# A change to a kernel

A Trainium2 kernel in Tile. Each change is traced through the code before it is run; then its result is given, and at the end why.

## The inputs

From the reference program:

~~~python
kernel_name = 'mk_recurrent_d1_jaxref_r2_9564ea'
_drawn_inputs = setup_inputs
def setup_inputs(seed: int=0):
    np.random.seed(seed)
    _w = jnp.asarray
    def _L0_attn_setup():
        import jax, jax.numpy as jnp
        import numpy as np
        D_MODEL = 1024
        N_HEADS = 16
        HEAD_DIM = D_MODEL // N_HEADS
        SCALE = HEAD_DIM ** (-0.5)
        key = jax.random.key(seed)
        ks = jax.random.split(key, 9)
        B, L, D = (4, 2048, D_MODEL)
        s = 1.0 / np.sqrt(D)
        inp = {'x': jax.random.normal(ks[0], (B, L, D), dtype=jnp.float32)}
        inp['Wq'] = jax.random.normal(ks[1], (D, D), dtype=jnp.float32) * s
        inp['bq'] = jnp.zeros((D,), dtype=jnp.float32)
        inp['Wk'] = jax.random.normal(ks[2], (D, D), dtype=jnp.float32) * s
        inp['bk'] = jnp.zeros((D,), dtype=jnp.float32)
        inp['Wv'] = jax.random.normal(ks[3], (D, D), dtype=jnp.float32) * s
        inp['bv'] = jnp.zeros((D,), dtype=jnp.float32)
        inp['Wo'] = jax.random.normal(ks[4], (D, D), dtype=jnp.float32) * s
        inp['bo'] = jnp.zeros((D,), dtype=jnp.float32)
        return inp
    _L0_attn_in = _L0_attn_setup()
    def _L0_ffn_setup():
        import jax, jax.numpy as jnp
        import numpy as np
        E = 8
        K = 2
        CAP = 256
        H = 1024
        F = 4096
        key = jax.random.key(seed)
        ks = jax.random.split(key, 6)
        inp = {'hidden_states': jax.random.normal(ks[0], (2, 512, H), jnp.float32), 'router_w': jax.random.normal(ks[1], (E, H), jnp.float32) * (0.01 / np.sqrt(H)), 'w1': jax.random.normal(ks[2], (F, H), jnp.float32) * (1.0 / np.sqrt(H)), 'b1': jax.random.normal(ks[3], (F,), jnp.float32) * 0.01, 'w2': jax.random.normal(ks[4], (H, F), jnp.float32) * (1.0 / np.sqrt(F)), 'b2': jax.random.normal(ks[5], (H,), jnp.float32) * 0.01}
        return inp
    _L0_ffn_in = _L0_ffn_setup()
    _d = {'L0_attn_x': _L0_attn_in['x'], 'L0_attn_Wq': _L0_attn_in['Wq'], 'L0_attn_bq': _L0_attn_in['bq'], 'L0_attn_Wk': _L0_attn_in['Wk'], 'L0_attn_bk': _L0_attn_in['bk'], 'L0_attn_Wv': _L0_attn_in['Wv'], 'L0_attn_bv': _L0_attn_in['bv'], 'L0_attn_Wo': _L0_attn_in['Wo'], 'L0_attn_bo': _L0_attn_in['bo'], 'L0_ffn_router_w': _L0_ffn_in['router_w'], 'L0_ffn_w1': _L0_ffn_in['w1'], 'L0_ffn_b1': _L0_ffn_in['b1'], 'L0_ffn_w2': _L0_ffn_in['w2'], 'L0_ffn_b2': _L0_ffn_in['b2']}
    _x0 = _d['L0_attn_x']
    _d['L0_attn_x'] = jax.random.normal(jax.random.fold_in(jax.random.key(seed), 1), (4, 1024, 1024), dtype=_x0.dtype)
    del _x0
    return _d
def setup_inputs(seed=0):
    import zlib
    import numpy as np
    out = dict(_drawn_inputs(seed))
    spreads = {'L0_attn_bq': (0.0, 0.432),
     'L0_attn_bk': (0.0, 0.333),
     'L0_attn_bv': (0.0, 0.1),
     'L0_attn_bo': (0.0, 2.0)}
    factors = {'L0_ffn_b1': 8.0, 'L0_ffn_b2': 8.0}
    for name, (base, spread) in spreads.items():
        noise = np.random.default_rng([zlib.crc32(name.encode()), seed]).standard_normal(out[name].shape)
        drawn = base * np.exp(spread * noise) if base else spread * noise
        out[name] = jnp.asarray(drawn.astype(out[name].dtype))
    for name, factor in factors.items():
        out[name] = (out[name] * factor).astype(out[name].dtype)
    return out
~~~

## The kernel

This version passes the check below. Parts that the changes do not touch are left out, as marked.

~~~python
from contextlib import ExitStack
import concourse.bass as bass
import concourse.tile as tile
from concourse import mybir
from concourse._compat import with_exitstack
from concourse.masks import make_identity, make_upper_triangular
F32 = mybir.dt.float32
F32R = mybir.dt.float32r
BF16 = mybir.dt.bfloat16
I32 = mybir.dt.int32
AF = mybir.ActivationFunctionType
ALU = mybir.AluOpType
AX = mybir.AxisListType
PSUM = bass.MemoryType.PSUM
DRAM = bass.MemoryType.DRAM
P = 128
NT = 4096
D = 1024
NF = 4096
NE = 8
CAP = 256
NSEL = NE * CAP
HEAD = NSEL + CAP
L = 1024
BT = 512
NJ = BT // P
DC = D // P
NQ = 4
SQ = 32
NA = P // SQ
FQ = D // NA
NB = BT // SQ
KC = 2
NK = DC // KC
NC = NT // P
EPS = 1e-5
NXIN = 4
TP = 2 * BT
NP = NSEL // TP
AHEAD = 3
# ... lines 41 to 57 left out
):
    nc = tc.nc
    cp = ctx.enter_context(tc.tile_pool(name="const", bufs=1))
    dp = ctx.enter_context(tc.tile_pool(name="dp", bufs=1, space=DRAM))
    big = ctx.enter_context(tc.tile_pool(name="big", bufs=2))
    early = ctx.enter_context(tc.tile_pool(name="early", bufs=1))
    ht = early.tile([P, 4, BT], F32, name="ht")
    first = ctx.enter_context(ExitStack())
    gone = ctx.enter_context(ExitStack())
    kp = first.enter_context(tc.tile_pool(name="kp", bufs=1))
    wp = first.enter_context(tc.tile_pool(name="wp", bufs=AHEAD))
    tp = first.enter_context(tc.tile_pool(name="tp", bufs=2))
    xp = gone.enter_context(tc.tile_pool(name="xp", bufs=2, side="right"))
    wrp = gone.enter_context(tc.tile_pool(name="wrp", bufs=AHEAD, side="right"))
    trp = first.enter_context(tc.tile_pool(name="trp", bufs=2, space=PSUM))
    mmp = first.enter_context(tc.tile_pool(name="mmp", bufs=4, space=PSUM))
    xnd = dp.tile([nt, D], F32, name="xnd")
    kvs = dp.tile([nt, D], F32, name="kvs")
    lst = dp.tile([nt, 2], I32, name="lst")
    xtd = [dp.tile([7 * 2 * P, 4 * BT], F32, name=f"xtd_{p}") for p in range(NP)]
    ident = kp.tile([P, P], F32, name="ident")
    make_identity(nc, ident)
    tri = kp.tile([P, P], BF16, name="tri")
    make_upper_triangular(nc, tri, val=1.0, diag=True)
    ones_b = kp.tile([P, P], BF16, name="ones_b")
    nc.gpsimd.memset(ones_b, 1.0)
    ones = kp.tile([P, BT], F32, name="ones")
    nc.gpsimd.memset(ones, 1.0)
    mhalf = kp.tile([P, 1], F32, name="mhalf")
    nc.gpsimd.memset(mhalf, -0.5)
    acol = cp.tile([P, 1], F32, name="acol")
    for a in range(NA):
        nc.gpsimd.memset(acol[a * SQ : (a + 1) * SQ], float(a))
    ssum = kp.tile([2 * NE, NE], F32, name="ssum")
# ... lines 92 to 94 left out
    x0 = big.tile([P, 2, NJ, D], F32, tag="xt", name="x0")
    for j in range(NJ):
        nc.sync.dma_start(x0[:, 0, j], x[j * P : (j + 1) * P, :])
    lg = kp.tile([P, NE, NC], F32, name="lg")
    carry = kp.tile([P, 6 * DC], F32, name="carry")[:, :DC]
    def load_piece(src, n):
        wr = wrp.tile([P, DC, P], F32, tag="wr", name=f"wr_{n}")
        nc.sync.dma_start(wr, src)
        return wr
    def split_piece(pool, wr, n):
        ws = pool.tile([P, 2, DC, P], F32R, tag="ws", name=f"ws_{n}")
        split((ws[:, 0], ws[:, 1]), wr)
        return ws
    class Stream:
        def __init__(self, pool, ahead, srcs, name):
            self.pool, self.ahead, self.srcs, self.name = pool, ahead, srcs, name
            self.loaded, self.split, self.used = [], [], 0
        def load(self, upto):
            while len(self.loaded) < min(upto, len(self.srcs)):
                n = f"{self.name}{len(self.loaded)}"
                self.loaded.append(load_piece(self.srcs[len(self.loaded)], n))
        def prepare(self, upto):
            while len(self.split) < min(upto, len(self.srcs)):
                j = len(self.split)
                self.load(j + 1)
                self.split.append(split_piece(self.pool, self.loaded[j], f"{self.name}{j}"))
        def next(self, ahead=None):
            i = self.used
            self.used += 1
            self.prepare(i + (ahead or self.ahead))
            self.load(i + 2 * self.ahead - 1)
            return self.split[i]
    def products(ps, ws, mv, c0=0, c1=BT):
        for k in range(DC):
            nc.tensor.matmul(ps, ws[:, 0, k], mv[:, 0, k, c0:c1], start=k == 0, stop=False)
            nc.tensor.matmul(ps, ws[:, 0, k], mv[:, 1, k, c0:c1], start=False, stop=False)
            nc.tensor.matmul(ps, ws[:, 1, k], mv[:, 0, k, c0:c1], start=False, stop=k == DC - 1)
    def split(dst, src):
        nc.scalar.copy(dst[0], src)
        nc.vector.tensor_tensor(dst[1], src, dst[0].bitcast(F32), ALU.subtract)
    def apart(ins, group):
        tc.declare_no_dep(ins.ins, group=group, reason="rows of their own")
        tc.add_to_no_dep_group(group, ins.ins)
    tasks = []
    def put(items, at=0, every=1):
        for i, stages in enumerate(items):
            for k, stage in enumerate(stages, at + i * every):
                while len(tasks) <= k:
                    tasks.append([])
                if stage:
                    tasks[k].append(stage)
    def step():
        if tasks:
            for t in tasks.pop(0):
                t()
    def finish():
        while tasks:
            step()
    def moments(xin, n):
        st = tp.tile([P, 2, 6], F32, tag="st", name=f"st_{n}")
        for h in range(2):
            nc.vector.bn_stats(st[:, h], xin[:, h * 512 : (h + 1) * 512])
        mv = tp.tile([P, 2], F32, tag="mv", bufs=3, name=f"mv_{n}")
        nc.vector.bn_aggr(mv, st)
        ve = tp.tile([P, 1], F32, tag="ve", bufs=3, name=f"ve_{n}")
        nc.vector.tensor_scalar(ve, mv[:, 1:2], EPS, None, ALU.add)
        r = tp.tile([P, 1], F32, tag="r", bufs=3, name=f"r_{n}")
        nc.gpsimd.tensor_tensor(r, ve, mhalf, ALU.pow)
        return mv, ve, r
    def normed(xin, mv, ve, r, n, xn=None):
        t = tp.tile([P, 1], F32, tag="nt", name=f"nt_{n}")
        nc.vector.scalar_tensor_tensor(t, r, r, ve, ALU.mult, ALU.mult)
        nc.vector.tensor_scalar(t, t, -0.5, 1.5, ALU.mult, ALU.add)
        nc.vector.tensor_tensor(r, r, t, ALU.mult)
        if xn is None:
            xn = xp.tile([P, D], F32, tag="xn", name=f"xn_{n}")
        nc.vector.tensor_scalar(xn, xin, mv[:, 0:1], r, ALU.subtract, ALU.mult)
        return xn
    def by_quarter(rows_ap, r0, n, c0=0, w=FQ):
        return [
            rows_ap[r0 : r0 + n * SQ, a * FQ + c0 : a * FQ + c0 + w].rearrange(
                "(b j) f -> j b f", j=SQ
            )
            for a in range(NA)
        ]
    def part_of(t, a):
        return t[a * SQ : (a + 1) * SQ]
    in_order = [False]
    def in_turn(ins):
        if not in_order[0]:
            tc.keep_in_program_order(ins)
    def turned(dst, g):
        t = nc.vector.transpose(
            dst.rearrange("p c (b j) -> p b c j", j=SQ),
            g.rearrange("p (b c i) -> p b c i", b=NA, i=SQ),
        )
        in_turn(t)
    def columns(xt, c0, c1):
        w = xt.shape[-1]
        return slice(c0 % w, c0 % w + c1 - c0)
    def into_xt(xt, j, pt):
        cols = columns(xt, j * P, (j + 1) * P)
        split((xt[:, 0, :, cols], xt[:, 1, :, cols]), pt)
    def turn_rows(xt, j, g, n):
        pt = trp.tile([P, DC, P], F32, tag="tr", name=f"pt_{n}")
        turned(pt, g)
        into_xt(xt, j, pt)
    def by_chunk(t, order):
        return t.rearrange(f"p ({order} i) -> p a c i", a=NA, c=DC)
    def first_items(xt):
        def item(j):
            t = {}
            xj, nj = x0[:, 0, j], x0[:, 1, j]
            def stats():
                t["m"] = moments(xj, f"0_{j}")
            def turn():
                pt = trp.tile([P, DC, P], F32, tag="tr", name=f"pt_0_{j}")
                for c in range(DC):
                    nc.tensor.transpose(pt[:, c], nj[:, c * P : (c + 1) * P], ident)
                into_xt(xt, j, pt)
            def norm():
                normed(by_chunk(xj, "a c"), *t["m"], f"0_{j}", by_chunk(nj, "c a"))
            return stats, norm, turn
        return [item(j) for j in range(NJ)]
    def prep_item(xt, b, j, store):
# ... lines 220 to 222 left out
        def rows_in():
            t["x"] = xp.tile([P, D], F32, tag="xin", bufs=NXIN, name=f"xin_{n}")
            nc.sync.dma_start(t["x"], x[r0 : r0 + P, :])
        def stats():
            if store:
                nc.sync.dma_start(out[r0 : r0 + P, :], t["x"])
            t["m"] = moments(t["x"], n)
        def norm():
            t["n"] = normed(t["x"], *t["m"], n)
        def norm_out():
            nc.sync.dma_start(xnd[r0 : r0 + P, :], t["n"])
        def norm_in():
            g = xp.tile([P, D], F32, tag="xin", bufs=NXIN, name=f"xg_{n}")
            for a, src in enumerate(by_quarter(xnd, r0, NA)):
                nc.sync.dma_start(part_of(g, a).rearrange("p (b f) -> p b f", b=NA), src)
            t["g"] = g
# ... lines 239 to 242 left out
    def router(xt, b, j0, j1):
        w = (j1 - j0) * P
        cols = columns(xt, j0 * P, j1 * P)
        pl = mmp.tile([P, BT], F32, tag="mm", name=f"pl_{b}_{j0}")[:, :w]
# ... lines 247 to 252 left out
        lt = tp.tile([2 * NE, BT], F32, tag="t512", bufs=5, name=f"lt_{b}_{j0}")
        nc.scalar.copy(lt[:, :w], pl[: 2 * NE])
        def total():
            pr = mmp.tile([P, NJ, NE], F32, tag="mm", name=f"pr_{b}_{j0}")
            for j in range(j1 - j0):
                nc.tensor.matmul(pr[:, j], lt[:, j * P : (j + 1) * P], ssum, start=True, stop=True)
            nc.vector.tensor_copy(
                lg[:, :, b * NJ + j0 : b * NJ + j1],
                pr[:, : j1 - j0].rearrange("p j e -> p e j"),
            )
        return total
    def router_item(xt, b, j0=0, j1=NJ):
        t = {}
        def logits():
            t["total"] = router(xt, b, j0, j1)
        return [logits, lambda: t["total"]()]
    def put_block(xt, b, at, j0=0, j1=NJ, store=True):
        for j, k in zip(range(j0, j1), at):
            put([prep_item(xt, b, j, store)], k)
        put([router_item(xt, b, j0, j1)], at[j1 - j0 - 1] + 8)
    def elu1(ps, bcol, n, w):
        kb = tp.tile([P, BT], F32, tag="t512", bufs=5, name=f"kb_{n}")[:, :w]
        nc.scalar.activation(kb, ps, AF.Identity, bias=bcol)
        ex = tp.tile([P, BT], F32, tag="t512", bufs=5, name=f"ex_{n}")[:, :w]
        nc.vector.tensor_scalar(ex, kb, 0.0, None, ALU.min)
        nc.scalar.activation(ex, ex, AF.Exp)
        step()
        nc.vector.scalar_tensor_tensor(kb, kb, 1.0, ex, ALU.add, ALU.max)
        return kb
    stores = []
    def store_sums(**queue):
        while stores:
            stores.pop(0)(**queue)
    class Part:
        def __init__(self, xt, b, c0=0, c1=BT):
            self.xt, self.b, self.c0, self.c1 = xt, b, c0, c1
            self.w, self.r0 = c1 - c0, b * BT + c0
            self.x0 = columns(xt, c0, c1).start
            self.nb = self.w // SQ
        def chunk(self, e):
            self.n = f"{self.b}_{self.c0}_{e}"
            self.ps = [
                mmp.tile([P, BT], F32, tag="mm", name=f"p{a}_{self.n}")[:, : self.w]
                for a in "kv"
            ]
        def products(self, i, ws, c0=0, c1=None):
            c1 = self.w if c1 is None else c1
            products(self.ps[i][:, c0:c1], ws, self.xt, self.x0 + c0, self.x0 + c1)
        def keys(self, e):
            self.ph = elu1(self.ps[0], bk[:, e : e + 1], self.n, self.w)
        def sums(self, e, end=False):
# ... lines 304 to 307 left out
            ks = tp.tile([P, BT], F32, tag="t512", bufs=5, name=f"ks_{self.n}")[:, :w]
# ... lines 309 to 314 left out
            if c == 0:
                tag, bufs, nb = ("ke", 1, self.nb) if end else ("kr", 2, NB)
                self.rows = kq.tile(
# ... lines 318 to 322 left out
            if c == DC // 2 - 1:
                def store(t=self.rows[:, : self.nb], queue=nc.scalar):
                    for a, dst in enumerate(by_quarter(kvs, r0, self.nb, h * FQ // 2, FQ // 2)):
                        queue.dma_start(dst, part_of(t, a).rearrange("p b c i -> p b (c i)"))
# ... lines 327 to 357 left out
    def routing(rp, ncol):
        def t3(name, dt=F32):
            return rp.tile([P, NE, ncol], dt, name=f"{name}_{ncol}")
        def t2(name, dt=F32):
            return rp.tile([P, ncol], dt, name=f"{name}_{ncol}")
        def over_e(a):
            return a.rearrange("p e c -> p c e")
        def wide(a):
            return a.unsqueeze(1).to_broadcast([P, NE, ncol])
# ... lines 367 to 372 left out
        oh = rp.tile([P, NE, 2, ncol], BF16, name=f"oh_{ncol}")
        ohf = oh.rearrange("p e k c -> p (e k c)")
        keep_on = rp.tile([P, NE, 2 * ncol], F32, name=f"keep_on_{ncol}")
        rank = t3("rank")
        work = rp.tile([P, NE, 2, ncol], F32, name=f"work_{ncol}")
        row = rp.tile([P, ncol, 2], I32, name=f"row_{ncol}")
        slot = t2("slot", I32)
        def constants():
            nc.gpsimd.iota(
                rank, pattern=[[-1, NE], [0, ncol]], base=NE, channel_multiplier=0,
                allow_small_or_imprecise_dtypes=True,
            )
            nc.gpsimd.iota(tid_i, pattern=[[P, ncol]], base=0, channel_multiplier=1)
            nc.gpsimd.tensor_copy(tid, tid_i)
            nc.gpsimd.memset(keep_on, 1.0)
            nc.gpsimd.memset(keep_on[:, :, 0:1], 0.0)
# ... lines 389 to 409 left out
        def places():
            pp = mmp.tile([P, 512], F32, tag="mm", name=f"pp_{ncol}")[:, :w]
            nc.tensor.matmul(pp, tri, ohf, start=True, stop=True)
            pa = mmp.tile([P, 512], F32, tag="mm", name=f"pa_{ncol}")[:, :w]
            nc.tensor.matmul(pa, ones_b, ohf, start=True, stop=True)
            cnt = rp.tile([P, NE], F32, name=f"cnt_{ncol}")
# ... lines 416 to 419 left out
            inc = rp.tile([P, w], F32, name=f"inc_{ncol}")
# ... lines 421 to 435 left out
        def slots():
            p2 = mmp.tile([P, 2, ncol], F32, tag="mm", name=f"p2_{ncol}")
# ... lines 438 to 449 left out
        def scatters():
            for c in range(ncol):
                apart(
                    nc.gpsimd.indirect_dma_start(
                        out=lst,
                        out_offset=bass.IndirectOffsetOnAxis(ap=slot[:, c : c + 1], axis=0),
                        in_=row[:, c],
                        in_offset=None,
                    ),
                    f"lst{ncol}",
                )
        return [constants, best, places, slots, scatters]
    def new_xt(n):
        return big.tile([P, 2, DC, BT], F32R, tag="xt", name=f"xt_{n}")
    class Slots:
        def __init__(self, s):
            self.s = s
            self.it = cp.tile([P, NJ, 2], I32, name=f"it_{s}")
            self.half = cp.tile([P, 2, NJ], I32, name=f"half_{s}")
            self.raw = cp.tile([P, NB, 1], I32, name=f"raw_{s}")
            self.at = cp.tile([P, NB, 1], I32, name=f"at_{s}")
            self.eighth = cp.tile([P, 2, NB], I32, name=f"eighth_{s}")
        def places(self):
            rows_ap = lst[self.s * BT : (self.s + 1) * BT, :]
            for a in range(NA):
                in_turn(
                    nc.gpsimd.dma_start(
                        part_of(self.raw, a),
                        rows_ap[:, 0:1].rearrange("(b j) w -> j b w", j=SQ),
                    )
                )
            in_turn(
                nc.gpsimd.tensor_scalar(self.at, self.raw, float(NA), acol, ALU.mult, ALU.add)
            )
        def load(self):
            rows_ap = lst[self.s * BT : (self.s + 1) * BT, :]
            in_turn(nc.gpsimd.dma_start(self.it, rows_ap.rearrange("(j p) w -> p j w", p=P)))
            for h in range(2):
                nc.gpsimd.tensor_scalar(
                    self.eighth[:, h], self.at[:, :, 0], 2.0, float(h), ALU.mult, ALU.add
                )
                nc.gpsimd.tensor_scalar(
                    self.half[:, h], self.it[:, :, 0], 2.0, float(h), ALU.mult, ALU.add
                )
        def weight(self, j):
            return self.it.bitcast(F32)[:, j, 1:2]
        def quarters(self, g, src, j):
            for b in range(NA):
                gather(
                    g[:, b * FQ : (b + 1) * FQ],
                    src.rearrange("n (a f) -> (n a) f", a=NA),
                    self.at[:, j * NA + b],
                )
        def eighths(self, g, src, h, j):
            for b in range(NA):
                gather(
                    g[:, b * P : (b + 1) * P],
                    src.rearrange("n (a h f) -> (n a h) f", a=NA, h=2),
                    self.eighth[:, h, j * NA + b : j * NA + b + 1],
                )
    def gather(dst, src, idx):
        in_turn(
            nc.gpsimd.indirect_dma_start(
                out=dst,
                out_offset=None,
                in_=src,
                in_offset=bass.IndirectOffsetOnAxis(ap=idx, axis=0),
            )
        )
# ... lines 519 to 521 left out
            def fetch():
                for i in range(2):
                    g[i] = buf(f"g{p}_{j}_{i}")
                    slots[2 * p + i].quarters(g[i], xnd, j)
            def turn():
                for i in range(2):
                    r = buf(f"x{p}_{j}_{i}")
                    turned(r.rearrange("p (c t) -> p c t", c=DC), g[i])
                    v[0, i], v[1, i] = r[:, :BT], r[:, BT:]
            def out_of(i, src):
                o = buf(f"o{p}_{j}_{i}")
                oh = o.bitcast(F32R).rearrange("p (u h k t) -> h p u k t", u=2, h=2, k=2)
                split((oh[0], oh[1]), src.rearrange("p (u k t) -> p u k t", u=2, k=2))
                dst = xtd[p].rearrange("(i u p) (s t) -> i u p s t", i=7, u=2, s=4)[i - 1]
                for u, ou in enumerate(o.rearrange("p (u s t) -> u p s t", u=2, s=4)):
                    nc.gpsimd.dma_start(dst[u, :, :, j * P : (j + 1) * P], ou)
            def plain():
                out_of(1, v[0, 0])
                out_of(2, v[1, 0])
            def sums():
                t = buf(f"t{p}_{j}")
                v["t1"], v["t2"] = t[:, :BT], t[:, BT:]
                nc.vector.tensor_tensor(v["t1"], v[0, 1], v[0, 0], ALU.subtract)
                nc.vector.tensor_tensor(v["t2"], v[1, 1], v["t1"], ALU.subtract)
                out_of(6, v["t2"])
            def sums2():
                nc.vector.tensor_tensor(v[0, 1], v[1, 1], v[0, 1], ALU.subtract)
                nc.vector.tensor_tensor(v[1, 0], v[1, 0], v["t2"], ALU.subtract)
                out_of(7, v[0, 1])
                out_of(5, v["t1"])
            def rest():
                out_of(4, v[1, 0])
                out_of(3, v[1, 1])
            return fetch, turn, plain, sums, sums2, rest
        return [item(j) for j in range(NJ)]
    def kv_srcs(blocks):
        return [w[e] for _ in range(blocks) for e in range(DC) for w in (wk, wv)]
# ... lines 559 to 561 left out
    stream = Stream(wp, AHEAD, srcs, "w")
    stream.load(2)
    bs = cp.tile([P, 3 * DC + NF // P], F32, name="bs")
    nc.sync.dma_start(bs, bias)
    bq, bk, bv = (bs[:, i * DC : (i + 1) * DC] for i in range(3))
    b1 = bs[:, 3 * DC :]
    rw_raw = kp.tile([P, DC, NE], F32, name="rw_raw")
    nc.sync.dma_start(rw_raw, rw)
    rws = kp.tile([P, DC, 2 * NE], F32R, name="rws")
    def store_x0():
        for j in range(NJ):
            nc.sync.dma_start(out[j * P : (j + 1) * P, :], x0[:, 0, j])
    def store_n0(j):
        xn = xp.tile([P, D], F32, tag="xn", name=f"n0_{j}")
        nc.vector.tensor_copy(by_chunk(xn, "a c"), by_chunk(x0[:, 1, j], "c a"))
        nc.sync.dma_start(xnd[j * P : (j + 1) * P, :], xn)
    order = {mybir.EngineType.PE, mybir.EngineType.DVE, mybir.EngineType.Activation}
    kq = first.enter_context(tc.tile_pool(name="kq", bufs=2))
    slots = [Slots(s) for s in range(NSEL // BT)]
    def chosen_items():
        def item(i, j):
            g = xp.tile([P, D], F32, tag="xin", bufs=NXIN, name=f"gx_{i}_{j}")
            def turn():
                turned(
                    work[:, 2 * i : 2 * i + 2, :, j * P : (j + 1) * P].rearrange(
                        "p h c t -> p (h c) t"
                    ),
                    g,
                )
            slots[i].quarters(g, xnd, j)
            return turn
        return [lambda i=i, j=j: item(i, j) for i in range(2) for j in range(NJ)]
    def chosen_sums():
        nc.vector.tensor_tensor(work[:, 2], work[:, 3], work[:, 2], ALU.subtract)
        nc.vector.tensor_tensor(ht, work[:, 2], work[:, 0], ALU.add)
    def left_quarter(dst, src, i, j):
        nc.sync.dma_start(
            dst.rearrange("p m (k f) -> p m k f", k=4),
            src[4 * i : 4 * i + 4, :, 4 * j : 4 * j + 4].rearrange("m p k f -> p m k f"),
        )
    later = {}
    uid = [0]
    def name(n):
        uid[0] += 1
        return f"{n}_{uid[0]}"
    class Unit:
        def __init__(self, side, i):
            pool = later["fu" if (i + 1) % 3 < 2 else "fp"]
            self.t = pool.tile(
                [P, 2, 2 * BT], F32R, tag=f"{side}{(i + 1) % 3}", name=name(side)
            )
        def cast(self, src):
            self.src = src
            shape = dict(a=src.shape[1])
            self.parts = [self.t[:, h].rearrange("p (a f) -> p a f", **shape) for h in range(2)]
            nc.scalar.copy(self.parts[0], src)
        def low(self):
            nc.vector.tensor_tensor(
                self.parts[1], self.src, self.parts[0].bitcast(F32), ALU.subtract
            )
    def by_chunks(t):
        return [t[:, 2 * u : 2 * u + 2] for u in range(2)]
    def by_blocks(t):
        return [t[:, :, u * 2 * P : (u + 1) * 2 * P] for u in range(2)]
    raw = [early.tile([P, 4, BT], F32, name=f"raw_{i}") for i in range(2)]
    begun = {"a": [], "b": []}
    def room_for_units():
        gone.close()
        later["fu"] = ctx.enter_context(
            tc.tile_pool(name="fu", bufs=1, side="right", reuse_waits="tile")
        )
    def first_units():
        for side, parts in (("a", by_blocks(raw[0])), ("b", by_chunks(work[:, 0]))):
            for u in range(2):
                begun[side].append(Unit(side, 2 + u))
                begun[side][u].cast(parts[u])
        for u in range(2):
            for side in "ab":
                begun[side][u].low()
    with tc.manual_schedule(engines=order), tc.tile_pool(name="rp", bufs=1) as rp:
        xt = new_xt("0")
# ... lines 643 to 649 left out
        def router_weights():
            split((rws[:, :, 0:NE], rws[:, :, NE : 2 * NE]), rw_raw)
        xh = None
        for b in range(nhead):
# ... lines 654 to 658 left out
            if b < nhead - 1:
                nxt = new_xt(f"{b + 1}")
                put_block(nxt, b + 1, (0, 1, 2, 4) if b == nhead - 2 else (0, 2, 4, 6))
            if b == nhead - 3 and chead:
                xh = kp.tile([P, 2, DC, BT // 2], F32R, name="xh")
# ... lines 664 to 670 left out
            if b == nhead - 1:
# ... lines 672 to 679 left out
                work = big.tile([P, 4, NK, BT], F32, tag="xt", name="work")
# ... lines 681 to 683 left out
                for at in (16, 18, 19, 20, 22, 23, 25, 26):
                    put([[lambda: turns.pop(0)()]], at=at // half)
                put([[chosen_sums]], at=27 // half)
                put([[sl.places] for sl in slots[2:]], at=28 // half)
                put([[sl.load] for sl in slots], at=28 // half)
                put([[lambda i=i: left_quarter(raw[i], w1, i, 0)] for i in range(2)])
            kv_block(parts, stream, list(turn[2:]) if b == 0 else [], b == nhead - 1)
            if b < nhead - 1:
                xt = nxt
        finish()
    store_sums(queue=nc.gpsimd)
    first.close()
    sp = ctx.enter_context(tc.tile_pool(name="sp", bufs=9, reuse_waits="tile"))
    sp.tile([P, 2 * P], F32, tag="room", bufs=1, name="room")
    fp = ctx.enter_context(tc.tile_pool(name="fp", bufs=1, reuse_waits="tile"))
    later["fp"] = fp
    fps = ctx.enter_context(tc.tile_pool(name="fps", bufs=2, space=PSUM, reuse_waits="tile"))
    bq1, nbq = (cp.tile([P, DC], F32, name=n) for n in ("bq1", "nbq"))
    nc.gpsimd.tensor_scalar(bq1, bq, 1.0, None, ALU.add)
    nc.gpsimd.tensor_scalar(nbq, bq, -1.0, None, ALU.mult)
    PHASES = ("load", "pre", "cast0", "evac", "low0", "add", "cast1", "low1", "post", "raw")
    hooks = {}
    plan = []
    def on(n, phase, f):
        hooks.setdefault((n, phase), []).append(f)
    def quarter(n, pool=fp):
        return pool.tile([P, 4, BT], F32, name=n)
    raw += [quarter(f"raw_{i}") for i in range(2, 5)]
    hid = big.tile([P, 4, NK, BT], F32, tag="xt", name="hid")
    hq = {(i, j): hid[:, 2 * i + j] for i in range(2) for j in range(2)}
    hq["t"] = ht
    yq = {(i, j): work[:, 2 * i + j] for i in range(2) for j in range(2)}
    yq[0] = quarter("y0")
    def small(n):
        return sp.tile([P, D], F32, tag="s4", name=name(n))
    def sub(dst, a, b):
        nc.vector.tensor_tensor(dst, a, b, ALU.subtract)
    def plus(dst, a, b):
        nc.vector.tensor_tensor(dst, a, b, ALU.add)
    def whole(t):
        return t.rearrange("p a f -> p (a f)")
    def of_chunks(t):
        v = t.rearrange("p h (k f) -> p h k f", k=2)
        return lambda h, k, m: v[:, h, k, m * P : (m + 1) * P]
    def of_blocks(t):
        v = t.rearrange("p h (m k f) -> p h m k f", m=4, k=2)
        return lambda h, k, m: v[:, h, m, k]
    def all_chunks(t):
        v = t.rearrange("p h (k f) -> p h k f", k=2)
        return lambda h, k: v[:, h, k]
    def built(n, side, src, halves, view):
        units = plan_at(n)[side]
        plan_at(n)[side + "view"] = view
        if n == 1:
            units.update(enumerate(begun[side]))
            return
        for u in range(2):
            def cast(u=u):
                x = Unit(side, 2 * n + u)
                x.cast(halves(src())[u])
                units[u] = x
            on(n - 1, f"cast{u}", cast)
            on(n - 1, f"low{u}", lambda u=u: units[u].low())
    def fetched(n, p, i):
        units = plan_at(n)["b"]
        def load():
            src = tokens(p, i)
            for u in range(2):
                x = units[u] = Unit("b", 2 * n + u)
                nc.sync.dma_start(flat(x), src[u])
        on(n - 1, "load", load)
        plan_at(n)["bview"] = all_chunks
    def tokens(p, i):
        return xtd[p].rearrange("(i u p) f -> i u p f", i=7, u=2)[i - 1]
    def flat(x):
        return x.t.bitcast(F32).rearrange("p h f -> p (h f)")
    def plan_at(n):
        while len(plan) < n:
            plan.append({"a": {}, "b": {}})
        return plan[n - 1]
    def multiply(n):
        s = plan_at(n)
        if s["first"]:
            s["ps"][0] = fps.tile([P, 4, BT], F32, tag="ps", bufs=2, name=name("ps"))
        ps = s["ps"][0]
# ... lines 769 to 771 left out
        for u, m in order_of:
            a, b = s["aview"](s["a"][u].t), s["bview"](s["b"][u].t)
            for k in range(2):
                for i, (h, l) in enumerate(((0, 0), (0, 1), (1, 0))):
                    nc.tensor.matmul(
                        ps[:, m],
# ... lines 778 to 783 left out
    ROWS = (1, 6, 2, 7, 5, 4, 3)
    COLS = (1, 2, 6, 5, 7, 3, 4)
    def chains(n0, order, groups):
        where = {i: [None] for g in groups for i in g[:1]}
        for g in groups:
            for i in g:
                k = order.index(i)
                plan_at(n0 + 1 + k).update(first=i == g[0], ps=where[g[0]])
    def left_weights(n0, src, view=None):
        q = dict(zip(((0, 0), (1, 0), (1, 1), "t", (0, 1)), raw))
        raw[:] = (q[k] for k in ((0, 0), "t", (1, 0), (1, 1), (0, 1)))
        def load(*keys):
            for key in keys:
                left_quarter(q[key], src, *key)
        if n0:
            on(n0 - 4, "raw", lambda: load((0, 0)))
            on(n0 - 3, "raw", lambda: load((1, 0)))
        on(max(n0 - 2, -1), "raw", lambda: load((1, 1)))
        on(n0 - 1, "raw", lambda: load((0, 1)))
        on(n0, "add", lambda: sub(q["t"], q[0, 0], q[1, 0]))
        on(n0 + 1, "pre", lambda: plus(q[1, 0], q[1, 0], q[1, 1]))
        on(n0 + 1, "pre", lambda: sub(q[0, 0], q[1, 0], q[0, 0]))
        on(n0 + 3, "add", lambda: sub(q[0, 1], q[0, 1], q[0, 0]))
        for k, key in enumerate(((0, 0), (0, 0), (0, 1), "t", (1, 0), (1, 1), (0, 1))):
            built(n0 + 1 + k, "a", lambda key=key: q[key], by_blocks, of_blocks)
    def right_weights(n0, src, ahead=0):
        q = dict(zip(((0, 0), (0, 1), (1, 1), "t", (1, 0)), raw))
        raw[:] = (q[k] for k in ("t", (0, 1), (0, 0), (1, 1), (1, 0)))
        def load(*keys):
            for i, j in keys:
                nc.sync.dma_start(
                    q[i, j].rearrange("p (a k) f -> p a (k f)", a=2),
                    src[j, 2 * i : 2 * i + 2].rearrange("a p k f -> p a (k f)"),
                )
        on(n0 - 4, "raw", lambda: load((0, 0), (0, 1)))
        on(n0 - 3, "raw", lambda: load((1, 1)))
        on(n0 - 1, "raw", lambda: load((1, 0)))
        def t1():
            sub(q["t"], q[0, 1], q[0, 0])
            sub(q[0, 1], q[1, 1], q[0, 1])
        on(n0 - 1 - ahead, "post" if ahead else "add", t1)
        on(n0, "post", lambda: sub(q[0, 0], q[1, 1], q["t"]))
        on(n0 + 5, "add", lambda: sub(q[1, 0], q[1, 0], q[0, 0]))
        for k, key in enumerate(((0, 0), (1, 0), (0, 0), "t", (0, 1), (1, 1), (1, 0))):
            built(n0 + 1 + k, "b", lambda key=key: q[key], by_chunks, all_chunks)
    def left_tokens(n0, h):
        on(n0 + 1, "post", lambda: plus(h["t"], h[0, 1], h[1, 1]))
        on(n0 + 2, "pre", lambda: sub(h[0, 1], h[0, 0], h[0, 1]))
        on(n0 + 2, "pre", lambda: sub(h[0, 0], h["t"], h[0, 0]))
        on(n0 + 4, "add", lambda: sub(h[1, 0], h[1, 0], h[0, 0]))
        for k, key in enumerate(((0, 0), (1, 0), (0, 0), "t", (0, 1), (1, 0), (1, 1))):
            built(n0 + 1 + k, "a", lambda key=key: h[key], by_chunks, of_chunks)
    def right_tokens(n0, p):
        if n0:
            for k, i in enumerate(ROWS):
                fetched(n0 + 1 + k, p, i)
            return
        x = {(i, j): work[:, 2 * j + i] for i in range(2) for j in range(2)}
        t2 = hq["t"]
        on(1, "add", lambda: sub(x[0, 0], x[1, 1], t2))
        on(3, "add", lambda: sub(x[1, 0], x[1, 0], t2))
        keys = {1: (0, 0), 2: (1, 0), 3: (1, 1), 4: (1, 0), 5: (0, 0), 7: (0, 1)}
        for k, i in enumerate(ROWS):
            built(1 + k, "b", lambda i=i: t2 if i == 6 else x[keys[i]], by_chunks, all_chunks)
            def keep(k=k, i=i):
                for u in range(2):
                    nc.sync.dma_start(tokens(p, i)[u], flat(plan_at(1 + k)["b"][u]))
            on(k + 1, "raw", keep)
    def features(n0, p, src, act, then=None):
        h = dict(hq)
        left_weights(n0, src)
        right_tokens(n0, p)
        chains(n0, ROWS, ((1, 2), (6, 7, 4), (5, 3)))
        ps = {k: plan_at(n0 + k)["ps"] for k in range(1, 8)}
        def e1():
            nc.scalar.copy(whole(h[1, 0]), whole(ps[1][0]))
        def more(k, key, base):
            plus(h[key], ps[k][0], h[base])
        def c11():
            act(h[0, 0], ps[3][0], 0, 0)
        def last(k, key, base):
            more(k, key, base)
            act(h[key], h[key], *key)
        if then:
            for k, key, src in (
                (4, (0, 0), ps[3]), (6, (1, 1), None), (7, (1, 0), None), (8, (0, 1), None)
            ):
                on(
                    n0 + k, "add" if src else "post",
                    lambda key=key, src=src: then(h[key], src[0] if src else h[key], *key),
                )
        on(n0 + 2, "evac", e1)
        on(n0 + 3, "evac", lambda: more(2, (0, 1), (1, 0)))
        on(n0 + 4, "evac", c11)
        on(n0 + 5, "evac", lambda: more(4, (1, 1), (1, 0)))
        on(n0 + 6, "evac", lambda: last(5, (1, 1), (1, 1)))
        on(n0 + 7, "evac", lambda: last(6, (1, 0), (1, 0)))
        on(n0 + 8, "evac", lambda: last(7, (0, 1), (0, 1)))
        return h
    def over_blocks(row):
        return row.unsqueeze(1).to_broadcast([P, 4, BT])
    def hidden(n0, p, s):
        def act(dst, src, i, j):
            for m in range(4):
                fc = s * DC + i * 4 + m
                nc.scalar.activation(dst[:, m], src[:, m], AF.Gelu, bias=b1[:, fc : fc + 1])
        return features(n0, p, w1[s * DC : (s + 1) * DC], act)
    def outputs(n0, h, src, ahead=0):
        left_tokens(n0, h)
        right_weights(n0, src, ahead)
        chains(n0, COLS, ((1,), (2,), (6, 7, 4), (5, 3)))
        return {k: plan_at(n0 + k)["ps"] for k in range(1, 8)}
    def ffn_out(n0, h, s, y):
        ps = outputs(n0, h, w2[s])
        new = list(yq) if s == 0 else []
        def first(k, key, j):
            new.remove(key)
            if j is None:
                nc.scalar.copy(whole(y[key]), whole(ps[k][0]))
            else:
                plus(y[key], ps[k][0], over_blocks(y["b"][:, j * BT : (j + 1) * BT]))
        def add(k, key, j):
            if key in new:
                first(k, key, j)
            else:
                plus(y[key], ps[k][0], y[key])
        if s == 0:
            def row():
                y["b"] = small("b2")
                nc.gpsimd.dma_start(y["b"], rows[0:1, :].broadcast_to([P, D]))
            on(n0, "load", row)
        for k, key, j in (
            (1, 0, None), (2, (0, 0), 0), (3, (0, 1), 1), (4, (1, 1), 1), (5, (1, 1), 1),
            (6, (0, 1), 1), (7, (1, 0), 0),
        ):
            on(n0 + k + 1, "evac", lambda k=k, key=key, j=j: add(k, key, j))
    def queries(n0, p):
        kvt = {}
        def fetch(i, j):
            g = kvt["g", i, j] = [small("gk") for _ in range(2)]
            for jj in range(4):
                slots[2 * p + j].eighths(
                    g[jj // 2][:, jj % 2 * BT : (jj % 2 + 1) * BT], kvs, i, jj
                )
        def turn(i, j):
            t = kvt[i, j] = []
            for half in range(2):
                t.append(small("kv"))
                for jj in range(2):
                    turned(
                        t[half].rearrange("p (c f) -> p c f", c=4)[:, :, jj * P : (jj + 1) * P],
                        kvt["g", i, j][half][:, jj * BT : (jj + 1) * BT],
                    )
        def act(dst, src, i, j):
            if dst is src:
                r = [small("ex") for _ in range(2)]
                r = [r[m // 2][:, m % 2 * BT : (m % 2 + 1) * BT] for m in range(4)]
            else:
                r = [dst[:, m] for m in range(4)]
            kvt["r", i, j] = r
            for m in range(4):
                e = 4 * i + m
                nc.scalar.activation(r[m], src[:, m], AF.Relu, bias=nbq[:, e : e + 1], scale=-1.0)
                nc.scalar.activation(r[m], r[m], AF.Exp, scale=-1.0)
        def then(dst, src, i, j):
            for m in range(4):
                e = 4 * i + m
                nc.vector.scalar_tensor_tensor(
                    dst[:, m], src[:, m], bq1[:, e : e + 1], kvt["r", i, j][m], ALU.add, ALU.max
                )
            for half in range(2):
                c = dst[:, :, half * 2 * P : (half + 1) * 2 * P]
                nc.vector.scalar_tensor_tensor(
                    c, c, (D // 16) ** -0.5,
                    kvt[i, j][half].rearrange("p (c f) -> p c f", c=4), ALU.mult, ALU.mult,
                )
        h = features(n0, p, wq, act, then)
        for k, d, key in (
            (-14, 2, (0, 0)), (-12, 2, (1, 1)), (-6, 3, (1, 0)), (1, 2, (0, 1))
        ):
            on(n0 + k, "load", lambda key=key: fetch(*key))
            on(n0 + k + d, "post", lambda key=key: turn(*key))
        return h
    def finals(n0, y, p):
        def total(key):
            plus(y[key], y[key], y[0])
        for k, key in ((2, (0, 0)), (2, (1, 1)), (2, (0, 1)), (4, (1, 0))):
            on(n0 + k, "add", lambda key=key: total(key))
        def silu(key):
            for m in range(4):
                nc.scalar.activation(
                    y[key][:, m], y[key][:, m], AF.Silu, scale=slots[2 * p + key[0]].weight(m)
                )
        for k, key in ((2, (0, 0)), (2, (1, 1)), (3, (0, 1)), (3, (1, 0))):
            on(n0 + 7 + k, "post", lambda key=key: silu(key))
    def result(n0, h, y, p):
        ps = outputs(n0, h, wo[0], 1)
        c = {}
        def row():
            c["b"] = small("bo")
            nc.gpsimd.dma_start(c["b"], rows[1:2, :].broadcast_to([P, D]))
        on(n0, "load", row)
        def pair(t):
            return [x.rearrange("p (m f) -> p m f", m=2) for x in t]
        def e1():
            c[1] = pair([small("e1") for _ in range(2)])
            for half in range(2):
                src = ps[1][0][:, 2 * half : 2 * half + 2]
                plus(c[1][half], src, c["b"][:, BT:].unsqueeze(1).to_broadcast([P, 2, BT]))
            c[0] = y[0]
            plus(c[0], ps[1][0], over_blocks(c["b"][:, :BT]))
        def done(key, parts):
            i, j = key
            for m in range(4):
                src = parts(m)
                apart(
                    nc.gpsimd.indirect_dma_start(
                        out=out.rearrange("n (a f) -> (n a) f", a=2),
                        out_offset=bass.IndirectOffsetOnAxis(
                            ap=slots[2 * p + i].half[:, j, m : m + 1], axis=0
                        ),
                        in_=src,
                        in_offset=None,
                        compute_op=ALU.add,
                    ),
                    "out",
                )
        def c11():
            t = pair([small("c11") for _ in range(2)])
            for half in range(2):
                v = slice(2 * half, 2 * half + 2)
                plus(t[half], ps[2][0][:, v], c[0][:, v])
                nc.vector.tensor_tensor(t[half], t[half], y[0, 0][:, v], ALU.mult)
            done((0, 0), lambda m: t[m // 2][:, m % 2])
        def more(k, key):
            c[key] = h["t" if key == (0, 1) else (0, 1)]
            for half in range(2):
                v = slice(2 * half, 2 * half + 2)
                plus(c[key][:, v], ps[k][0][:, v], c[1][half])
        def last(k, key, base):
            rows_of = range(4) if n0 + k == len(plan) else [slice(0, 4)]
            for v in rows_of:
                plus(c[base][:, v], ps[k][0][:, v], c[base][:, v])
                nc.vector.tensor_tensor(c[base][:, v], c[base][:, v], y[key][:, v], ALU.mult)
            done(key, lambda m: c[base][:, m])
# ... lines 1029 to 1035 left out
    n0 = 0
# ... lines 1037 to 1063 left out
def kernel_body(ctx: ExitStack, tc: tile.TileContext, *args: bass.AP):
    nc = tc.nc
    ip = ctx.enter_context(tc.tile_pool(name="ip", bufs=1))
    leasti = ip.tile([P, 1], I32, name="leasti")
    tile_first_tokens(tc, *args, leasti, HEAD)
    least = nc.values_load(leasti[0:1, 0:1], min_val=0, max_val=NT)
    with tc.If(least < CAP):
        tile_first_tokens(tc, *args, leasti, NT)
_INS = ["x", "wq", "wk", "wv", "w1", "w2", "wo", "rw", "bias", "rows"]
def _laid_out(**a):
    import numpy as np
    def pieces(w):
        o = w.shape[0]
        w = w.reshape(o // P, P, NA, DC, SQ).transpose(0, 2, 4, 3, 1)
        return np.ascontiguousarray(w).reshape(o // P, P, DC, P)
    def columns(b):
        return b.reshape(-1, P).T
    def row_pieces(w):
        o, i = w.shape
        w = w.T.reshape(i // D, NK, KC, P, 2, D // 2)
        return np.ascontiguousarray(w.transpose(0, 4, 1, 3, 2, 5)).reshape(
            i // D, 2, NK, P, DC, P
        )
# ... lines 1087 to 1105 left out
def kernel(**inputs):
# ... lines 1107 to 1111 left out
    args = [
        nc.dram_tensor(
# ... lines 1114 to 1117 left out
    out = nc.dram_tensor("out_0", (NT, D), F32, kind="ExternalOutput").ap()
# ... lines 1119 to 1123 left out
~~~

## The check

Each version is built for the chip and then run in the instruction-level simulator with its race detector on. The run must end, and the outputs must be finite and agree with the reference within bounds. A version can fail by a data race, a semaphore race, a deadlock, NaN or inf, wrong values, a read of memory that it has not written, or a refusal by the build. The simulator fills memory that was never written with NaN and refuses most reads of bytes that still belong to an earlier tile. Tile gives a tile its slot at its first write; tiles of one tag take their slots in the order in which the code first writes them, while other ready work may be reordered; a deadlock over slots is found when the kernel is built.

## Change 1, to the kernel above

~~~diff
--- before.py
+++ after.py
@@ -594,10 +594,11 @@
     def chosen_sums():
         nc.vector.tensor_tensor(work[:, 2], work[:, 3], work[:, 2], ALU.subtract)
         nc.vector.tensor_tensor(ht, work[:, 2], work[:, 0], ALU.add)
-    def left_quarter(dst, src, i, j):
-        nc.sync.dma_start(
+    def left_quarter(dst, src, i, j, queue=nc.sync, **how):
+        queue.dma_start(
             dst.rearrange("p m (k f) -> p m k f", k=4),
             src[4 * i : 4 * i + 4, :, 4 * j : 4 * j + 4].rearrange("m p k f -> p m k f"),
+            **how,
         )
     later = {}
     uid = [0]
@@ -693,10 +694,11 @@
         finish()
     store_sums(queue=nc.gpsimd)
     first.close()
-    sp = ctx.enter_context(tc.tile_pool(name="sp", bufs=9, reuse_waits="tile"))
-    sp.tile([P, 2 * P], F32, tag="room", bufs=1, name="room")
     fp = ctx.enter_context(tc.tile_pool(name="fp", bufs=1, reuse_waits="tile"))
     later["fp"] = fp
+    fp.tile([P, 2 * P], F32, name="room")
+    brow = fp.tile([P, D], F32, name="brow")
+    spare = [fp.tile([P, 2, 2 * BT], F32R, tag=f"{side}2", name=f"{side}2") for side in "ab"]
     fps = ctx.enter_context(tc.tile_pool(name="fps", bufs=2, space=PSUM, reuse_waits="tile"))
     bq1, nbq = (cp.tile([P, DC], F32, name=n) for n in ("bq1", "nbq"))
     nc.gpsimd.tensor_scalar(bq1, bq, 1.0, None, ALU.add)
@@ -708,12 +710,15 @@
         hooks.setdefault((n, phase), []).append(f)
     def quarter(n, pool=fp):
         return pool.tile([P, 4, BT], F32, name=n)
-    raw += [quarter(f"raw_{i}") for i in range(2, 5)]
+    y0 = quarter("y0")
+    last_raw = quarter("raw_4")
+    raw += [quarter(f"raw_{i}") for i in range(2, 4)] + [last_raw]
+    sp = ctx.enter_context(tc.tile_pool(name="sp", bufs=8, reuse_waits="tile"))
     hid = big.tile([P, 4, NK, BT], F32, tag="xt", name="hid")
     hq = {(i, j): hid[:, 2 * i + j] for i in range(2) for j in range(2)}
     hq["t"] = ht
     yq = {(i, j): work[:, 2 * i + j] for i in range(2) for j in range(2)}
-    yq[0] = quarter("y0")
+    yq[0] = y0
     def small(n):
         return sp.tile([P, D], F32, tag="s4", name=name(n))
     def sub(dst, a, b):
@@ -791,20 +796,24 @@
                 plan_at(n0 + 1 + k).update(first=i == g[0], ps=where[g[0]])
     def left_weights(n0, src, view=None):
         q = dict(zip(((0, 0), (1, 0), (1, 1), "t", (0, 1)), raw))
-        raw[:] = (q[k] for k in ((0, 0), "t", (1, 0), (1, 1), (0, 1)))
+        raw[:] = (q[k] for k in ((0, 0), (1, 0), "t", (1, 1), (0, 1)))
         def load(*keys):
             for key in keys:
                 left_quarter(q[key], src, *key)
         if n0:
             on(n0 - 4, "raw", lambda: load((0, 0)))
             on(n0 - 3, "raw", lambda: load((1, 0)))
-        on(max(n0 - 2, -1), "raw", lambda: load((1, 1)))
+        on(n0 - 2, "raw", lambda: left_quarter(q["t"], src, 1, 0))
+        on(
+            n0 - 1, "load",
+            lambda: left_quarter(q["t"], src, 1, 1, nc.gpsimd, accum_op=ALU.add),
+        )
         on(n0 - 1, "raw", lambda: load((0, 1)))
-        on(n0, "add", lambda: sub(q["t"], q[0, 0], q[1, 0]))
-        on(n0 + 1, "pre", lambda: plus(q[1, 0], q[1, 0], q[1, 1]))
-        on(n0 + 1, "pre", lambda: sub(q[0, 0], q[1, 0], q[0, 0]))
+        on(n0, "raw", lambda: load((1, 1)))
+        on(n0, "add", lambda: sub(q[1, 0], q[0, 0], q[1, 0]))
+        on(n0 + 1, "pre", lambda: sub(q[0, 0], q["t"], q[0, 0]))
         on(n0 + 3, "add", lambda: sub(q[0, 1], q[0, 1], q[0, 0]))
-        for k, key in enumerate(((0, 0), (0, 0), (0, 1), "t", (1, 0), (1, 1), (0, 1))):
+        for k, key in enumerate(((0, 0), (0, 0), (0, 1), (1, 0), "t", (1, 1), (0, 1))):
             built(n0 + 1 + k, "a", lambda key=key: q[key], by_blocks, of_blocks)
     def right_weights(n0, src, ahead=0):
         q = dict(zip(((0, 0), (0, 1), (1, 1), "t", (1, 0)), raw))
@@ -909,7 +918,7 @@
                 plus(y[key], ps[k][0], y[key])
         if s == 0:
             def row():
-                y["b"] = small("b2")
+                y["b"] = brow
                 nc.gpsimd.dma_start(y["b"], rows[0:1, :].broadcast_to([P, D]))
             on(n0, "load", row)
         for k, key, j in (
@@ -980,7 +989,7 @@
         ps = outputs(n0, h, wo[0], 1)
         c = {}
         def row():
-            c["b"] = small("bo")
+            c["b"] = brow
             nc.gpsimd.dma_start(c["b"], rows[1:2, :].broadcast_to([P, D]))
         on(n0, "load", row)
         def pair(t):
~~~

### Trace

1. The diff, hunk by hunk.
   - `left_quarter` gains `queue` and `**how`.
   - `sp` goes from `bufs=9` to `bufs=8`, loses its `room` tag, and is opened after `fp`. `fp` now declares `room`, `brow`, `spare` (tags `a2`, `b2`), then `y0`, `raw_4`, `raw_2`, `raw_3`. `yq[0]` becomes the early `y0`.
   - `left_weights` forms q10+q11 in `q["t"]` by a plain load plus an accumulating DMA, puts q00-q10 in `q[1, 0]`, loads `(1, 1)` later, and changes the `raw` order, the key order and one `max(n0 - 2, -1)`.
   - `b2` and `bo` move from `small(...)` to `brow`.

2. Space. `s4` is [128, 1024] F32, 4 KiB per partition. Old: `sp` 36 + 1 KiB; `fp` three raws 24, `y0` 8, `a2` and `b2` 16; total 85 KiB. New: `fp` 1 + 4 + 16 + 32 = 53 KiB and `sp` 32 KiB; total 85 KiB. There is no growth. `spare` and `room` are never written, so by the slot rule they claim nothing at run time; the tag of `spare` is the one that `Unit` uses, with the same shape.

3. Are the new sums right? In the old code t = q00-q10, q10 = q10+q11, q00 = q10+q11-q00. In the new code `sub(q[1, 0], q[0, 0], q[1, 0])` at n0 "add" gives q00-q10, and `sub(q[0, 0], q["t"], q[0, 0])` at n0+1 "pre" gives q10+q11-q00. Keys k=3 and k=4 swap `"t"` and `(1, 0)` accordingly. `(1, 1)` is loaded at n0 "raw" and cast at n0+5. The values agree.

4. Is the accumulating DMA legal and ordered? The source is F32 DRAM, the destination F32 SBUF, and the queue is GpSimd; the Trainium skill's page on DMA ties per-element accumulate to that software path. That page also says nothing holds the destination bytes against an earlier write in flight, so the plain load must be complete first. Both write the whole tile `q["t"]`, and Tile puts a wait between these two writers. That closes for n0 > 0: plain at n0-2 "raw", accumulate at n0-1 "load".

5. Is the n0 = 0 case the same? There the plain load of `q["t"]` is hooked at n = -2, where the old line clamped to -1 with `max(n0 - 2, -1)`. The loop over n lies in lines 1037 to 1063, which are left out. If it starts at -1, the accumulate at (-1, "load") would add onto `raw_3` that nobody wrote. The printed lines do not show the start; this stays open.

6. Do the rotated `raw` buffers collide? Left to right: raw[0] = q00, last read by the sub at n0+3 "add", reloaded at n0+3 "raw". raw[1] = q10, cast at n0+3, reloaded at the same "raw". raw[2] = t, cast at n0+4, reloaded at n0+4 "raw". raw[3] = q11, cast at n0+5, overwritten at n0+5 "post" (`ahead=1`) or n0+6 "add". Right to left: the new t is the right (1,1), cast at n0-2 and loaded at n0-2 "raw" behind it. The new q11 is the right (0,0), long finished. Each follows the last reader in phase order.

7. `brow` is written by `b2` at the load of ffn_out with s == 0 and read through that n0+8; `bo` is written at the load of `result` and read in `e1`. The accesses are to shared bytes of one tile, so Tile orders them. No slot is needed.

8. Does `small` still work with eight slots? In `queries` and `result` its tiles come in pairs. In `queries`, relative to n0:
   - -14: g00 (2 live).
   - -12 "load": g11 (4 live); "post": kv00 (6), then g00 is done (4).
   - -10 "post": kv11 (6), then g11 is done (4).
   - -6: g10 (6). -3 "post": kv10 (8), then g10 is done (6).
   - +1 "load": g01 (8).
   - +3 "post": `turn(0, 1)` needs kv01 half 0.

9. What could free a slot before that last write? Live are kv00, kv11, kv10, each two, and g01, two: eight. `then` for (0, 0) reads kv00 in `on(n0 + k, "add" ...)` with k=4, so at n0+4, after n0+3 "post". kv11 is read at n0+6 "post" and kv10 at n0+7 "post". g01 half 0 is released only after the two `turned` calls that write the new tile. So the first `turned` of kv01 needs a ninth slot.

10. Did nine fit? kv01 half 0 takes the ninth; its transposes finish g01 half 0; half 1 takes that slot. So the old peak is exactly nine, and the row tile was not in it: `bo` is loaded at n0+7 and `b2` is finished long before. Moving the rows to `brow` therefore does not pay for the lost slot.

11. Could VectorE run `then` (0, 0) first? It lies behind the transpose in the code on the same engine. Where VectorE keeps program order, the transpose waits for kv00's release and kv00's release waits behind the transpose: a cycle. `order` names DVE, and `in_turn` skips its own ordering only under `in_order[0]`, which suggests this section is also held in program order; the line that opens it is left out. Were VectorE free, `then` needs only `ps[3]`, bias and exp tiles, and could pass.

12. Other peaks: n0+6 "evac" has kv11, kv10, kv01 and `ex`, eight; "post" frees kv11 and `ex`. `result` needs `e1` two and `c11` two. These fit.

13. Weighing. The space, the sums, the `raw` rotation and `brow` hold. Two faults remain: the slot demand of nine against eight in `queries`, found when the kernel is built, and the possible missing load at n = -2. The slot cycle is the surer of the two, so a deadlock is the forecast, with doubt from the unseen scheduling lines.

Verdict before the run: it deadlocks (chance of passing: 19 in 100).

### Result

The version deadlocked.

~~~text
DeadlockException: Deadlock detected!
Tile kv_333_8250 (needed by I-8251, InstStreamTranspose from kernel.py::187) is waiting for a slot of tag 's4' of pool 'sp' (bufs=8); all of that tag's slots are held by gk_320_8069, gk_321_8070, kv_256_7186, kv_257_7189, kv_266_7316, kv_267_7319, kv_303_7822, kv_304_7825.
Tile ps_339_8332 (needed by I-8333, InstMatmult from kernel.py::781) is waiting for a slot of tag 'ps' of pool 'fps' (bufs=2); all of that tag's slots are held by ps_317_8016, ps_324_8127.
Tile a_343_8389 (needed by I-8390, InstTensorCopy from kernel.py::618) is waiting for a slot of tag 'a0' of pool 'fu' (bufs=1); all of that tag's slots are held by a_337_8310.
If the tiles on a line above must be live at the same time, raise bufs= for their tag or give some of them another tag.
  line 1128, in kernel: with tile.TileContext(nc) as tc:
~~~

## Trying a fix

Step 9 found it: `kv_333` waits while `gk_320`, `gk_321` and three `kv` pairs (256/257, 266/267, 303/304) fill `bufs=8`. `turn(0, 1)` must follow the n0+4 "add" that frees `kv_256`, `kv_257`. Step 5's load at -2 may never be run, so it is clamped too.

~~~diff
--- before.py
+++ after.py
@@ -804,7 +804,7 @@
             on(n0 - 4, "raw", lambda: load((0, 0)))
             on(n0 - 3, "raw", lambda: load((1, 0)))
-        on(n0 - 2, "raw", lambda: left_quarter(q["t"], src, 1, 0))
+        on(max(n0 - 2, -1), "raw", lambda: left_quarter(q["t"], src, 1, 0))
         on(
-            n0 - 1, "load",
+            n0 - 1, "raw",
             lambda: left_quarter(q["t"], src, 1, 1, nc.gpsimd, accum_op=ALU.add),
         )
@@ -969,5 +969,5 @@
         h = features(n0, p, wq, act, then)
         for k, d, key in (
-            (-14, 2, (0, 0)), (-12, 2, (1, 1)), (-6, 3, (1, 0)), (1, 2, (0, 1))
+            (-14, 2, (0, 0)), (-12, 2, (1, 1)), (-6, 3, (1, 0)), (1, 3, (0, 1))
         ):
             on(n0 + k, "load", lambda key=key: fetch(*key))
~~~

At n0+4 "post" six slots are held, so both new `kv` tiles fit; their reader comes at n0+8. The n0+6 peak stays eight and no space is added. For n0 = 0 the plain load and the accumulate now both sit at -1 "raw", in that order, well ahead of the first read at n0+1 "pre". The remaining doubt is the left-out loop over n and the untested accumulating DMA. A pass is likely. Chance of passing: 80 in 100.

The patched version passed the check.

The run bears out that the last `kv` pair gets its slots at n0+4 "post"; that two are free there is a count from the code, since one would be enough for a pass. The fault is cured, though the patched version was not run on a chip. Eight slots and the accumulating DMA stay; `turn(0, 1)` gives up one step of lead. The first hunk, which leaves the `s4` tiles alone, guesses at the left-out loop. No run tested it alone or showed that fault, and its move to "raw" places the accumulate later in the code for every n0.

## Why change 1 failed

Tiles of one tag claim their slots in code order, a rule of the check; the live counts come from the code. Nine slots protected the passing kernel: half 0 of the last `kv` pair took the ninth, and half 1 took the slot of the finished `gk` half. That `then` for `(0, 0)` could not pass the blocked transpose is likely VectorE program order, set on a left-out line.

On a chip. The build stops while the instructions are being ordered, so no program exists and nothing reaches a chip.

On a chip. The build stops while the instructions are being ordered, so no program exists and nothing reaches a chip.

The trace in hindsight. The forecast was right. Steps 8 to 10 decided it: eight held, a ninth needed.

Step 11 is false in "needs only `ps[3]`, bias and exp tiles": `then` also multiplies by `kvt[i, j][half]`, the `kv` tiles themselves. That step's program order on VectorE rested on a left-out line; the deadlock is consistent with it. Step 10's "`bo` is loaded at n0+7" and its claim about `b2` rest on left-out planning lines.

The failing version stopped in the build, and the patched version clamps step 5's load at n = -2 to -1. Its pass does not show whether the loop reaches -2.

To carry over. When a pool's `bufs` is cut, list the live tiles of the tag at each hooked phase, and ask whether the reader that frees the next slot is hooked before or after the write that needs it and, where it comes after, whether anything holds it behind that write.
